# A change to a kernel

A Trainium2 kernel in raw Bass. Each change is traced through the code before it is run; then its result is given, and at the end why.

## The inputs

From the reference program:

~~~python
kernel_name = 'mk_seq_preln_d1_jaxref_r8_c625b3'
~~~

The reference program's inputs, by name, type and shape:

~~~text
L0_attn_x: float32 [4, 1024, 256]
L0_attn_Wqa: float32 [256, 64]
L0_attn_Wqb: float32 [64, 3072]
L0_attn_Wkva: float32 [256, 128]
L0_attn_Wkvb: float32 [64, 4096]
L0_attn_Wout: float32 [2048, 256]
L0_ffn_gate_w: float32 [64, 256]
L0_ffn_mask_up_w: float32 [8, 256, 8]
L0_ffn_gate_proj_w: float32 [8, 176, 256]
L0_ffn_up_proj_w: float32 [8, 176, 256]
L0_ffn_down_proj_w: float32 [8, 256, 176]
L0_ffn_inv_map: int32 [8, 8]
~~~

## The kernel

This version passes the check below. Parts that the changes do not touch are left out, as marked.

~~~python
import numpy as np
import concourse.bass as bass
from concourse import mybir
from contextlib import ExitStack
F32 = mybir.dt.float32
F32R = mybir.dt.float32r
BF16 = mybir.dt.bfloat16
I32 = mybir.dt.int32
ALU = mybir.AluOpType
ACT = mybir.ActivationFunctionType
AX = mybir.AxisListType
B, N, D = 4, 1024, 256
H, NOPE, VD, ROPE = 16, 128, 128, 64
QH = NOPE + ROPE
RANK = 64
P = 128
KC = D // P
NT = N // P
PAIRS = H // 2
SCALE = 1.0 / np.sqrt(QH)
EPS = 1e-5
NEG = -3.0e38
G, GS, I, E, TOPK = 8, 8, 176, 64, 8
GI = G * I
MC = GI // P
GU = 2 * I
QC = 512
# ... lines 28 to 36 left out
def mm(nc, out, lhsT, rhs, start, stop):
    return nc.tensor.matmul(out, lhsT, rhs, start=start, stop=stop, skip_group_check=True)
# ... lines 39 to 44 left out
def vector_waits(nc, spots, semaphore, value):
    nc.vector.wait_ge(semaphore, value)
    nc.vector.memset(spots.next(), 0.0)
def attention_weights(nc, t, ins):
    with ExitStack() as ctx:
        def sb(name, shape, dt=F32):
            return ctx.enter_context(nc.sbuf_tensor(name, shape, dt))
        def sem(name):
            return ctx.enter_context(nc.semaphore(name))
# ... lines 54 to 61 left out
        ps = ctx.enter_context(nc.psum_tensor("wps", [P, 8, 512], F32))
# ... lines 63 to 133 left out
        def _(dve):
# ... lines 135 to 153 left out
            for h in range(H):
                r = 64 * (h % 2)
                dve.wait_ge(prod_h, h + 1)
                cols = wq[:, h // 2, 0, h % 2, 64:128]
# ... lines 158 to 162 left out
def attention(nc, t, ins):
    with ExitStack() as ctx:
        def sb(name, shape, dt=F32):
            return ctx.enter_context(nc.sbuf_tensor(name, shape, dt))
        def sem(name):
            return ctx.enter_context(nc.semaphore(name))
# ... lines 169 to 181 left out
        stats, aggr = sb("stats", [P, NT, 6]), sb("aggr", [P, NT, 2])
        vareps, std, rstd = sb("vareps", [P, NT]), sb("std", [P, NT]), sb("rstd", [P, NT])
        spot_v = Spots(sb("spot_v", [1, 64]))
        xn = psb[:, 0, 0:NT * D].rearrange("p (t d) -> p t d", t=NT)
        banks = ctx.enter_context(nc.psum_tensor("aps", [P, 8, 512], F32))
# ... lines 187 to 189 left out
        x_loaded, x_stored = sem("x_loaded"), sem("x_stored")
        zeroed = sem("v_zeroed")
        st1, st2, st3, st4, st5 = (sem("stats_done"), sem("aggr_done"), sem("vareps_done"), sem("std_done"),
                                   sem("rstd_done"))
        xn_ready = sem("xn_ready")
        xT_ps, xT_h, xT_l = sem("xT_ps"), sem("xT_h"), sem("xT_l")
# ... lines 196 to 211 left out
        x2_v = t.x2_dram.rearrange("b (t p) d -> b p t d", p=P)
# ... lines 213 to 233 left out
        def plan(g):
# ... lines 235 to 239 left out
            rest = xs[2:]
# ... lines 241 to 253 left out
        def _(sp):
            with sp.Fori(0, B) as b:
                sp.wait_ge(x_stored, b * 16 + 1)
                sp.dma_start(xb[:], x_v[bass.ds(b, 1)].rearrange("a p t d -> (a p) t d")).then_inc(x_loaded, 16)
                sp.dma_start(wqs[:].bitcast(F32), t.wq_dram[0]).then_inc(wq_loaded, 16)
                with sp.Fori(0, PAIRS) as r:
                    sp.wait_ge(q_ps, b * Q_BATCH + r * 4 + 4)
                    sp.dma_start(wqs[:].bitcast(F32), t.wq_dram[bass.ds(r + 1, 1)].rearrange("a p l h c -> (a p) l h c"))\
                        .then_inc(wq_loaded, 16)
                sp.wait_ge(q_ps, b * Q_BATCH + Q_BATCH)
                sp.wait_ge(x2_ready, b * NT + NT)
                sp.dma_start(x2_v[bass.ds(b, 1)].rearrange("a p t d -> (a p) t d"), xb[:]).then_inc(x_stored, 16)
            sp.wait_ge(x_stored, 16 * B + 1)
        @block.tensor
        def _(pe):
            with pe.Fori(0, B) as b:
                for n in range(4):
                    k, g = n // 2, n % 2
                    pe.wait_ge(xn_ready, b * NT + 4 * (g + 1))
# ... lines 273 to 275 left out
                    last.then_inc(xT_ps, 1)
                pe.wait_ge(xT_l, b * 4 + 4)
# ... lines 278 to 283 left out
                for c in range(NC2):
                    project(banks[:, 4 + c, :], t.wqa, slice(0, P), c).then_inc(xq_ps, 1)
                for c in range(NC2):
                    kb = (6, 0)[c]
                    project(banks[:, kb, :], t.wk, slice(0, P), c)
                    project(banks[0:64, kb + 1, :], t.wk, slice(P, 192), c).then_inc(k_ps, 1)
                for g in range(2):
                    for i in range(4):
                        tok = slice((4 * g + i) * P, (4 * g + i + 1) * P)
# ... lines 293 to 298 left out
                def q_job(slot, q, base):
                    a, c = UNITS[q % 4]
                    if q % 4 == 0:
                        pe.wait_ge(wq_loaded, base)
# ... lines 303 to 308 left out
                def s_job(slot, v, j, qbase):
# ... lines 310 to 313 left out
                    tok = slice((4 * c + j) * P, (4 * c + j + 1) * P)
# ... lines 315 to 323 left out
                    mm(nc, sps[:, slot, i, m - P:m], t.ident_b[:], t.mask_b[:], False, True).then_inc(s_ready, 1)
# ... lines 325 to 344 left out
                with pe.Fori(0, PAIRS) as r:
# ... lines 346 to 360 left out
                    def pv_job(n):
# ... lines 362 to 367 left out
                        cols = slice(64, 192) if a == 0 else slice(0, P)
# ... lines 369 to 396 left out
                for pr in range(PAIRS):
                    pe.wait_ge(ol_rdy, b * PAIRS + pr + 1)
                    for i in range(NT):
                        tok = slice(i * P, (i + 1) * P)
# ... lines 401 to 408 left out
        def _(act):
            with act.Fori(0, B) as b:
                act.wait_ge(st3, b + 1)
                nc.scalar.activation(std[:], vareps[:], ACT.Sqrt).then_inc(st4, 1)
                for n in range(4):
                    k, g = n // 2, n % 2
                    act.wait_ge(xT_ps, b * 4 + n + 1)
                    nc.scalar.copy(qh[:, k, g * QC:(g + 1) * QC], banks[:, n, :]).then_inc(xT_h, 1)
                for c in range(NC2):
                    act.wait_ge(xq_ps, b * 2 + c + 1)
                    nc.scalar.copy(xq[:, c * QC:(c + 1) * QC], banks[:, 4 + c, :]).then_inc(xq_h, 1)
# ... lines 420 to 425 left out
                for c in range(NC2):
                    cols = slice(c * QC, (c + 1) * QC)
                    act.wait_ge(k_add, b * 2 + c + 1)
                    nc.scalar.copy(kTh[:, cols], rot1[:, c, :]).then_inc(k_high, 1)
                def q_high_job(q, qbase):
                    a, c = UNITS[q % 4]
                    act.wait_ge(q_add, qbase + q + 1)
                    nc.scalar.copy(qh[:, a, c * QC:(c + 1) * QC], rot1[:, q % 2, :]).then_inc(q_high, 1)
# ... lines 434 to 447 left out
                with act.Fori(0, PAIRS) as r:
# ... lines 449 to 452 left out
                    def high_job(n):
# ... lines 454 to 456 left out
                        nc.scalar.copy(pTh[:, n % 3, s:QC], tps[:, n % 3, s:QC]).then_inc(t_high, 1)
                    def l_job(c):
                        act.wait_ge(l_ps, obase + c + 2)
                        slot = BSLOT[("l", c, 0)]
                        nc.scalar.copy(linv_b[:, c, :], sps[:, slot, 0, :]).then_inc(l_sb, 1)
                    late = []
                    for g in range(4):
                        due = []
# ... lines 465 to 484 left out
                for pr in range(PAIRS):
                    if pr >= 2:
                        act.wait_ge(y_used, b * (PAIRS - 1) + pr - 1)
                    nc.scalar.copy(qh[:, pr % 2, :], osb[:, pr, :]).then_inc(oh_rdy, 1)
        @block.vector
        def _(dve):
            nc.vector.memset(spot_v.tensor[:], 0.0).then_inc(x_stored, 1)
# ... lines 492 to 497 left out
            with dve.Fori(0, B) as b:
                dve.wait_ge(x_loaded, b * 16 + 16)
                for i in range(NT):
                    nc.vector.bn_stats(stats[:, i, :], xb[:, i, :]).then_inc(st1, 1)
                vector_waits(nc, spot_v, st1, b * NT + NT)
                for i in range(NT):
                    nc.vector.bn_aggr(aggr[:, i, :], stats[:, i, :]).then_inc(st2, 1)
                dve.wait_ge(st2, b * NT + NT)
                nc.vector.tensor_scalar(vareps[:], aggr[:, :, 1], EPS, None, ALU.add).then_inc(st3, 1)
                dve.wait_ge(st4, b + 1)
                nc.vector.reciprocal(rstd[:], std[:]).then_inc(st5, 1)
                dve.wait_ge(st5, b + 1)
                for i in range(NT):
                    nc.vector.tensor_scalar(xn[:, i, :], xb[:, i, :], aggr[:, i, 0:1], rstd[:, i:i + 1],
                                            ALU.subtract, ALU.mult).then_inc(xn_ready, 1)
                for n in range(4):
                    k, g = n // 2, n % 2
                    dve.wait_ge(xT_h, b * 4 + n + 1)
                    cols = slice(g * QC, (g + 1) * QC)
                    nc.vector.tensor_tensor(ql[:, k, cols], banks[:, n, :], qh[:, k, cols].bitcast(F32),
                                            ALU.subtract).then_inc(xT_l, 1)
                for c in range(NC2):
                    cols = slice(c * QC, (c + 1) * QC)
                    dve.wait_ge(xq_h, b * 2 + c + 1)
                    nc.vector.tensor_tensor(xq[64:128, cols], banks[64:128, 4 + c, :], xq[64:128, cols].bitcast(F32),
                                            ALU.subtract).then_inc(xq_rdy, 1)
                for c in range(NC2):
                    cols = slice(c * QC, (c + 1) * QC)
# ... lines 526 to 528 left out
                    nc.vector.tensor_tensor(rot2[:, c, :], banks[0:64, kb + 1, :], t.sinT[:, cols],
                                            ALU.mult).then_inc(k_rot, 1)
                for g in range(2):
                    dve.wait_ge(v_h, b * 2 + g + 1)
                    nc.vector.tensor_tensor(vl[:, 4 * g:4 * g + 4, 64:128],
                                            banks[:, 2 + g, 0:256].rearrange("p (t c) -> p t c", t=4),
                                            vh[:, 4 * g:4 * g + 4, 64:128].bitcast(F32), ALU.subtract).then_inc(v_rdy, 1)
                def max_job(v, j, sbase):
# ... lines 537 to 539 left out
                    nc.vector.tensor_reduce(out=nmax[:, v % 2, j:j + 1],
                                            in_=sps[:, slot, :, :].rearrange("p b n -> p (b n)")[:, 0:PW[c][j]],
                                            axis=AX.X, op=ALU.max, negate=True).then_inc(m_ready, 1)
                def inv_job(v, sbase, rep=None):
# ... lines 544 to 546 left out
                    nc.vector.reciprocal(linv[:, v % 2, :], lsum[:, v % 2, :]).then_inc(l_inv, 1)
                def rot_job(slot, q, qbase):
                    c = UNITS[q % 4][1]
                    cols = slice(c * QC, (c + 1) * QC)
# ... lines 551 to 554 left out
                    nc.vector.tensor_tensor(rot2[:, q % 2, :], sps[0:64, slot, 1, :], t.sinT[:, cols],
                                            ALU.mult).then_inc(q_rot, 1)
# ... lines 557 to 564 left out
                with dve.Fori(0, PAIRS) as r:
# ... lines 566 to 570 left out
                    def low_job(n):
                        s = t_cols(n)
                        dve.wait_ge(t_high, tbase + n + 1)
                        nc.vector.tensor_tensor(pTl[:, n % 3, s:QC], tps[:, n % 3, s:QC],
                                                pTh[:, n % 3, s:QC].bitcast(F32), ALU.subtract).then_inc(t_low, 1)
                    def o_job(c):
                        dve.wait_ge(pv_done, tbase + sum(TU[:2 * c + 2]) + 3)
                        dve.wait_ge(l_sb, obase + c + 1)
                        nc.vector.tensor_tensor(osb[:, bass.ds(r, 1), c * QC:(c + 1) * QC]
                                                .rearrange("p a n -> p (a n)"),
                                                ops, linv_b[:, c, :], ALU.mult).then_inc(o_sb, 1)
# ... lines 582 to 597 left out
                for pr in range(PAIRS):
                    dve.wait_ge(oh_rdy, b * PAIRS + pr + 1)
                    nc.vector.tensor_tensor(ql[:, pr % 2, :], osb[:, pr, :], qh[:, pr % 2, :].bitcast(F32),
                                            ALU.subtract).then_inc(ol_rdy, 1)
                for i in range(NT):
                    dve.wait_ge(y_ready, b * NT + i + 1)
                    nc.vector.tensor_tensor(xb[:, i, :], banks[:, i, 0:D], xb[:, i, :], ALU.add).then_inc(x2_ready, 1)
        @block.gpsimd
        def _(pool):
            def split(buf, oh, ol, added, high, done, n):
# ... lines 608 to 610 left out
                nc.gpsimd.tensor_tensor(ol, rot1[:, buf, :], oh.bitcast(F32), ALU.subtract).then_inc(done, 1)
            nc.gpsimd.memset(ones[:], 1.0).then_inc(l_rep, 1)
            pool.wait_ge(l_rep, 1)
            with pool.Fori(0, B) as b:
                for c in range(NC2):
                    pool.wait_ge(k_rot, b * 2 + c + 1)
                    cols = slice(c * QC, (c + 1) * QC)
                    split(c, kTh[:, cols], kTl[:, cols], k_add, k_high, k_rdy, b * 2 + c)
                def split_job(q, qbase):
                    a, c = UNITS[q % 4]
                    cols = slice(c * QC, (c + 1) * QC)
# ... lines 622 to 625 left out
                with pool.Fori(0, PAIRS) as r:
                    qbase = pool.snap(b * Q_BATCH + r * 4)
                    ubase = pool.snap(b * (PAIRS * 4 + 1) + r * 4)
                    def rep_job(u):
# ... lines 630 to 633 left out
                        nc.gpsimd.tensor_tensor(lrep[:, :, 64 * a:64 * a + 64],
                                                linv[:, u % 2, :].unsqueeze(2).to_broadcast([P, 4, 64]),
                                                ones[:].unsqueeze(2).to_broadcast([P, 4, 64]), ALU.mult)\
                            .then_inc(l_rep, 1)
                    rbase_o = pool.snap(b * (PAIRS * 2) + r * 2 + 1)
                    rep_job(0)
                    rep_job(1)
                    rep_job(2)
                    for q in range(4, 7):
                        split_job(q, qbase)
                    rep_job(3)
# ... lines 645 to 650 stand in the diff
        def sem(name):
            return ctx.enter_context(nc.semaphore(name))
        raw = sb("f_raw", [P, 3, MC * D])
        wth, wtl = sb("wth", [P, KC, 2 * GI], F32R), sb("wtl", [P, KC, 2 * GI], F32R)
        dh, dl = sb("dh", [P, MC, D], F32R), sb("dl", [P, MC, D], F32R)
        mu_raw, mu4 = sb("mu_raw", [P, KC, G, GS]), sb("mu4", [P, KC, G, 32])
        mwh, mwl = sb("mwh", [P, GU], F32R), sb("mwl", [P, GU])
        mw = sb("mw", [P, G, GU], F32R)
        gw_raw = sb("gw_raw", [E, D])
        gwh, gwl = sb("gwh", [P, KC, E], F32R), sb("gwl", [P, KC, E], F32R)
        hl_mask, eid = sb("hl_mask", [P, 2]), sb("eid", [P, 2])
        words = ins["inv_map"].shape[0] // E
        inv_raw = sb("inv_raw", [P, words * E], I32)
# ... lines 664 to 680 stand in the diff
        act_sb = sb("act_sb", [P, 2, GI])
        aTh, aTl = sb("aTh", [P, 2, MC, P], F32R), sb("aTl", [P, 2, MC, P], F32R)
        banks = ctx.enter_context(nc.psum_tensor("fps", [P, 8, 512], F32))
# ... lines 684 to 690 stand in the diff
        wT_ps, wT_sb, fl_ps, fl_sub, fl_exp = (sem("wselT_ps"), sem("wselT_sb"), sem("flat_ps"), sem("flat_shifted"),
                                               sem("flat_exp"))
        soft_rdy, sT_ps, sT_rdy = sem("soft_ready"), sem("sT_ps"), sem("sT_ready")
        gu_ps, silu_done, a_ready = sem("gate_up_ps"), sem("silu_done"), sem("a_ready")
        aT_ps, aT_h, aT_l, y_ps, o_ready = sem("aT_ps"), sem("aT_high"), sem("aT_low"), sem("y_ps"), sem("out_ready")
        block = ctx.enter_context(nc.Block())
        LOADS = 4 + G + 4 + G
        x2_v = t.x2_dram.rearrange("b (t p) d -> b p t d", p=P)
        out_v = out.rearrange("b (t p) d -> b p t d", p=P)
        raw_w = raw[:].rearrange("p w (m d) -> p w m d", m=MC)
        raw_d = raw[:, 2, :].rearrange("p (k c) -> p k c", k=KC)
        WJOBS = [("w", w, k, m, min(4, MC - m)) for w in range(2) for k in range(KC) for m in range(0, MC, 4)]
        WJOBS += [("d", 0, 0, m, min(2, MC - m)) for m in range(0, MC, 2)]
        WJOBS += [("r", 0, 0, 0, KC)]
        def w_dest(job, hi):
            kind, w, k, m, n = job
            if kind == "w":
                return (wth if hi else wtl)[:, k, w * GI + m * P:w * GI + (m + n) * P]
            if kind == "d":
                return (dh if hi else dl)[:, m:m + n, :].rearrange("p m d -> p (m d)")
            return (gwh if hi else gwl)[:].rearrange("p k e -> p (k e)")
        def w_bank(j):
# ... lines 713 to 718 stand in the diff
                sp.dma_start(raw_w[:, w], ins[name].rearrange("g i d -> (g i) d").rearrange("(m p) d -> p m d", p=P))\
                    .then_inc(loaded, 16)
            for g in range(G):
                sp.dma_start(raw_d[:, :, g * I:(g + 1) * I],
                             ins["down_proj_w"][g].rearrange("(k p) i -> p k i", p=P)).then_inc(loaded, 16)
                sp.dma_start(mu_raw[:, :, g, :],
                             ins["mask_up_w"][g].rearrange("(k p) i -> p k i", p=P)).then_inc(loaded, 16)
            sp.dma_start(gw_raw[:], ins["gate_w"]).then_inc(loaded, 16)
# ... lines 727 to 740 stand in the diff
            pe.wait_ge(loaded, N_LOADED)
            for j, (kind, w, k, m, n) in enumerate(WJOBS):
                if j >= 6:
                    pe.wait_ge(w_l, j - 5)
                if kind == "w":
                    for i in range(n):
                        last = nc.tensor.transpose(banks[:, j % 6, i * P:(i + 1) * P],
                                                   raw_w[:, w, m + i, k * P:(k + 1) * P], t.ident[:])
                elif kind == "d":
                    for i in range(n):
                        for kk in range(KC):
                            last = nc.tensor.transpose(banks[:, j % 6, i * D + kk * P:i * D + (kk + 1) * P],
# ... lines 753 to 760 left out
            for q in range(2):
                for gg in range(4):
                    g = 4 * q + gg
                    n = 0
                    for k in range(KC):
                        for part in (wth, wtl):
                            rhs = part[:, k, :].bitcast(F32).rearrange("p (w c) -> p w c", w=2)[:, :, g * I:(g + 1) * I]
                            last = mm(nc, banks[32 * gg:32 * gg + 32, 6 + q, 0:GU].rearrange("p (w c) -> p w c", w=2),
# ... lines 769 to 816 stand in the diff
                    mm(nc, ps, sT[:, g // 4, tok], mw[:, g, :], True, False)
                    for k in range(KC):
                        for j, (x, w) in enumerate(((xTh, wth), (xTh, wtl), (xTl, wth))):
                            last = mm(nc, ps2, x[:, k, tok], cols(w, k), False, k == KC - 1 and j == 2)
                    last.then_inc(gu_ps, 1)
                def transposes(i):
                    pe.wait_ge(a_ready, b * (NT * G) + (i + 1) * G)
# ... lines 824 to 830 left out
                def down(i):
                    if i >= 1:
                        pe.wait_ge(o_ready, b * NT + i)
                    pe.wait_ge(aT_l, b * (NT * 3) + 3 * i + 3)
                    for m in range(MC):
                        for j, (a, w) in enumerate(((aTh, dh), (aTh, dl), (aTl, dh))):
                            last = mm(nc, banks[:, 7, 0:D], a[:, i % 2, m, :], w[:, m, :],
                                      m == 0 and j == 0, m == MC - 1 and j == 2)
                    last.then_inc(y_ps, 1)
                for i in range(NT + 1):
                    for g in range(G):
                        if i < NT:
                            gate_up(i, g)
                        if i >= 1 and g == 2:
# ... lines 845 to 850 stand in the diff
                act.wait_ge(w_ps, j + 1)
                nc.scalar.copy(w_dest(job, True), w_bank(j)).then_inc(w_h, 1)
            for q in range(2):
                act.wait_ge(mw_ps, q + 1)
# ... lines 855 to 877 stand in the diff
                        if i >= 2 and q == 0:
                            act.wait_ge(y_ps, b * NT + i - 1)
                        n = min(4, MC - 4 * q)
                        nc.scalar.copy(aTh[:, i % 2, 4 * q:4 * q + n, :].rearrange("p m n -> p (m n)"),
                                       banks[:, 4 + q, 0:n * P]).then_inc(aT_h, 1)
# ... lines 883 to 899 stand in the diff
            nc.vector.tensor_scalar(inv_n[:], inv_f[:], 0.0, float(E), ALU.is_lt, ALU.mult).then_inc(chain, 1)
            dve.wait_ge(chain, 2)
            nc.vector.tensor_tensor(inv_f[:], inv_f[:], inv_n[:], ALU.add).then_inc(chain, 1)
            dve.wait_ge(chain, 3)
            for h in range(2):
                nc.vector.tensor_scalar(onehot[:, h, :], inv_f[:], eid[:, h:h + 1], None, ALU.is_equal)
            for j, job in enumerate(WJOBS):
                dve.wait_ge(w_h, j + 1)
                nc.vector.tensor_tensor(w_dest(job, False), w_bank(j), w_dest(job, True).bitcast(F32),
                                        ALU.subtract).then_inc(w_l, 1)
            for q in range(2):
                dve.wait_ge(mw_h, q + 1)
                nc.vector.tensor_tensor(mwl[:], banks[:, 6 + q, 0:GU], mwh[:].bitcast(F32), ALU.subtract).then_inc(chain, 1)
                dve.wait_ge(chain, 4 + 2 * q)
                nc.vector.tensor_scalar(mwl[:], mwl[:], hl_mask[:, 1:2], None, ALU.mult).then_inc(chain, 1)
                dve.wait_ge(chain, 5 + 2 * q)
                for gg in range(4):
                    rows = slice(32 * gg, 32 * gg + 32)
                    last = nc.vector.scalar_tensor_tensor(out=mw[rows, 4 * q + gg, :], in0=mwh[rows, :].bitcast(F32),
                                                          scalar=hl_mask[rows, 0:1], in1=mwl[rows, :],
# ... lines 920 to 992 stand in the diff
                        n = min(4, MC - 4 * q)
                        nc.vector.tensor_tensor(aTl[:, i % 2, 4 * q:4 * q + n, :].rearrange("p m n -> p (m n)"),
                                                banks[:, 4 + q, 0:n * P],
                                                aTh[:, i % 2, 4 * q:4 * q + n, :].rearrange("p m n -> p (m n)").bitcast(F32),
                                                ALU.subtract).then_inc(aT_l, 1)
# ... lines 998 to 1006 stand in the diff
                            low(i - 1)
                        if i >= 1 and g == 7:
# ... lines 1009 to 1014 stand in the diff
    with ExitStack() as ctx:
        t = Shared()
        t.wq_dram = nc.dram_tensor("wq_scratch", [PAIRS + 1, P, 2, 2, 192], F32, kind="Internal").ap()
        t.x2_dram = nc.dram_tensor("x2_scratch", [B, N, D], F32, kind="Internal").ap()
        t.ident = ctx.enter_context(nc.sbuf_tensor("ident", [P, P], F32))
        with ExitStack() as at:
            def sb(name, shape, dt=F32):
                return at.enter_context(nc.sbuf_tensor(name, shape, dt))
            t.ident_b, t.mask_b = sb("ident_b", [P, P], BF16), sb("mask_b", [P, P], BF16)
            t.cosT, t.sinT = sb("cosT", [P, N]), sb("sinT", [64, N])
            t.wk = sb("wk", [P, 2, KC, 192], F32R)
# ... lines 1026 to 1063 left out
~~~

## The check

Each version is built for the chip and then run in the instruction-level simulator with its race detector on. The run must end, and the outputs must be finite and agree with the reference within bounds. A version can fail by a data race, a semaphore race, a deadlock, NaN or inf, wrong values, a read of memory that it has not written, or a refusal by the build. The simulator fills memory that was never written with NaN and refuses most reads of bytes that still belong to an earlier tile.

## Change 1, to the kernel above

~~~diff
--- before.py
+++ after.py
@@ -645,6 +645,7 @@
                     split_job(7, qbase)
 def ffn(nc, t, ins, out):
     NG = B
+    HT, HN = NT // 2, N // 2
     with ExitStack() as ctx:
         def sb(name, shape, dt=F32):
             return ctx.enter_context(nc.sbuf_tensor(name, shape, dt))
@@ -664,17 +665,17 @@
         inv_f, inv_n, onehot = sb("inv_f", [P, E]), sb("inv_n", [P, E]), sb("onehot", [P, 2, E])
         x2 = sb("x2", [P, NT, D])
         spot_v = Spots(sb("f_spot_v", [1, 64]))
-        xn = raw[:, 0, 0:NT * D].rearrange("p (t d) -> p t d", t=NT)
+        xn = raw[:, 0, 0:HT * D].rearrange("p (t d) -> p t d", t=HT)
         xTh, xTl = sb("f_xTh", [P, KC, N], F32R), sb("f_xTl", [P, KC, N], F32R)
-        stats, aggr = sb("f_stats", [P, NT, 6]), sb("f_aggr", [P, NT, 2])
-        vareps, std, rstd = sb("f_vareps", [P, NT]), sb("f_std", [P, NT]), sb("f_rstd", [P, NT])
-        r1, r8 = sb("r1", [P, NT]), sb("r8", [P, NT * G])
-        lg, sc, rest, wsel = (raw[:, 1, n * NT * E:(n + 1) * NT * E].rearrange("p (t e) -> p t e", t=NT)
+        stats, aggr = sb("f_stats", [P, HT, 6]), sb("f_aggr", [P, HT, 2])
+        vareps, std, rstd = sb("f_vareps", [P, HT]), sb("f_std", [P, HT]), sb("f_rstd", [P, HT])
+        r1, r8 = sb("r1", [P, HT]), sb("r8", [P, HT * G])
+        lg, sc, rest, wsel = (raw[:, 1, n * HT * E:(n + 1) * HT * E].rearrange("p (t e) -> p t e", t=HT)
                               for n in range(4))
-        top = sb("top", [P, NT, 8])
-        wselT = sb("wselT", [P, 4, P])
-        soft_h = sb("soft_h", [P, NT * G, GS], F32R)
-        sst = raw[:, 2, 0:NT * G * 32].rearrange("p (m s) -> p m s", s=32)
+        top = sb("top", [P, HT, 8])
+        wselT = sb("wselT", [P, 2, P])
+        soft_h = sb("soft_h", [P, HT * G, GS], F32R)
+        sst = raw[:, 2, 0:HT * G * 32].rearrange("p (m s) -> p m s", s=32)
         sT = sb("sT", [P, 2, N], F32R)
         mass = sb("mass", [P, NT, G])
         sg = sb("sg", [P, 4, I])
@@ -684,7 +685,8 @@
         loaded, chain = sem("f_loaded"), sem("f_dve_chain")
         w_ps, w_h, w_l = sem("f_w_ps"), sem("f_w_high"), sem("f_w_low")
         mu_rdy, mw_ps, mw_h, mw_rdy = sem("mu_ready"), sem("mw_ps"), sem("mw_high"), sem("mw_ready")
-        x_loaded, x_stored = sem("f_x_loaded"), sem("f_x_stored")
+        x_loaded = [sem(f"f_x_loaded_{h}") for h in range(2)]
+        x_stored = sem("f_x_stored")
         st1, st2, st3, st4 = sem("f_stats_done"), sem("f_aggr_done"), sem("f_vareps_done"), sem("f_std_done")
         xn_ready, xT_ps, xT_h, xT_l = sem("f_xn_ready"), sem("f_xT_ps"), sem("f_xT_h"), sem("f_xT_l")
         lg_ps, lg_sub, lg_exp, w_sel = sem("logits_ps"), sem("logits_shifted"), sem("logits_exp"), sem("w_selected")
@@ -713,6 +715,13 @@
             kind, _, _, _, n = WJOBS[j]
             width = n * (P if kind == "w" else D if kind == "d" else E)
             return banks[:, j % 6, 0:width]
+        WINDOW = (4, 42)
+        PE_AT = {5: 0, 7: 1, 9: 2, 16: 3, 18: 4, 23: 5, 25: 6}
+        ACT_AT = {2: 0, 5: 1, 7: 2, 11: 3, 16: 4, 20: 5, 23: 6, 25: 7}
+        DVE_AT = {0: 0, 1: 1, 3: 2, 5: 3, 7: 4, 10: 5, 12: 6, 13: 7, 14: 8, 18: 9, 19: 10, 21: 11, 22: 12}
+        def due(at, n, h):
+            return at.get(n - WINDOW[1 - h])
+        assert WINDOW[0] + max(ACT_AT) < HT * G and WINDOW[1] + max(ACT_AT) < (NT + 1) * G
         @block.sync
         def _(sp):
             for w, name in ((0, "gate_proj_w"), (1, "up_proj_w")):
@@ -727,14 +736,24 @@
             sp.dma_start(hl_mask[:], ins["hl_mask"]).then_inc(loaded, 16)
             sp.dma_start(eid[:], ins["eid"]).then_inc(loaded, 16)
             sp.dma_start(inv_raw[:], ins["inv_map"].partition_broadcast(P)).then_inc(loaded, 16)
-            with sp.Fori(0, NG) as b:
-                sp.wait_ge(x_stored, b * (16 * NT) + 1)
-                sp.dma_start(x2[:], x2_v[bass.ds(b, 1)].rearrange("a p t d -> (a p) t d")).then_inc(x_loaded, 16)
-                for i in range(NT):
-                    sp.wait_ge(o_ready, b * NT + i + 1)
-                    sp.dma_start(out_v[bass.ds(b, 1), :, i, :].rearrange("a p d -> (a p) d"), x2[:, i, :])\
-                        .then_inc(x_stored, 16)
-            sp.wait_ge(x_stored, B * 16 * NT + 1)
+            def load(b, h):
+                sp.dma_start(x2[:, HT * h:HT * (h + 1), :],
+                             x2_v[bass.ds(b, 1), :, HT * h:HT * (h + 1), :].rearrange("a p t d -> (a p) t d"))\
+                    .then_inc(x_loaded[h], 16)
+            def store(b, h):
+                sp.wait_ge(o_ready, b * NT + HT * (h + 1))
+                sp.dma_start(out_v[bass.ds(b, 1), :, HT * h:HT * (h + 1), :].rearrange("a p t d -> (a p) t d"),
+                             x2[:, HT * h:HT * (h + 1), :]).then_inc(x_stored, 16)
+            load(0, 0)
+            load(0, 1)
+            with sp.Fori(0, NG - 1) as b:
+                for h in range(2):
+                    store(b, h)
+                    sp.wait_ge(x_stored, b * 32 + 16 * (h + 1))
+                    load(b + 1, h)
+            for h in range(2):
+                store(NG - 1, h)
+            sp.wait_ge(x_stored, 32 * NG)
         N_LOADED = 16 * (2 + 2 * G + 4)
         @block.tensor
         def _(pe):
@@ -769,48 +788,58 @@
                                       mu4[:, k, g, :], rhs, n == 0, n == 3)
                             n += 1
                 last.then_inc(mw_ps, 1)
-            with pe.Fori(0, NG) as b:
-                for n in range(4):
-                    k, g = n // 2, n % 2
-                    pe.wait_ge(xn_ready, b * NT + 4 * (g + 1))
-                    for i in range(4):
-                        last = nc.tensor.transpose(banks[:, n, i * P:(i + 1) * P],
-                                                   xn[:, 4 * g + i, k * P:(k + 1) * P], t.ident[:])
+            pe.wait_ge(mw_rdy, 2)
+            def router(b, h, part):
+                H = 2 * b + h
+                bank = banks[:, 3, :]
+                if part in (0, 1):
+                    k = part
+                    if k == 0:
+                        pe.wait_ge(xn_ready, H * HT + HT)
+                    else:
+                        pe.wait_ge(xT_l, H * 2 + 1)
+                    for i in range(HT):
+                        last = nc.tensor.transpose(bank[:, i * P:(i + 1) * P], xn[:, i, k * P:(k + 1) * P], t.ident[:])
                     last.then_inc(xT_ps, 1)
-                pe.wait_ge(xT_l, b * 4 + 4)
-                for i in range(NT):
-                    tok = slice(i * P, (i + 1) * P)
-                    for k in range(KC):
-                        for n, (x, w) in enumerate(((xTh, gwh), (xTh, gwl), (xTl, gwh))):
-                            last = mm(nc, banks[:, 4, i * E:(i + 1) * E], x[:, k, tok], w[:, k, :],
-                                      k == 0 and n == 0, k == KC - 1 and n == 2)
-                last.then_inc(lg_ps, 1)
-                pe.wait_ge(w_sel, b + 1)
-                for i in range(4):
-                    last = nc.tensor.transpose(banks[:, 5, i * P:(i + 1) * P],
-                                               wsel[:, 2 * i:2 * i + 2, :].rearrange("p t e -> p (t e)"), t.ident[:])
-                last.then_inc(wT_ps, 1)
-                pe.wait_ge(wT_sb, b + 1)
-                for i in range(NT):
-                    last = mm(nc, banks[:, 6, i * E:(i + 1) * E], wselT[:, i // 2, :], onehot[:, i % 2, :], True, True)
-                last.then_inc(fl_ps, 1)
-                pe.wait_ge(soft_rdy, b * 4 + 4)
-                for n in range(4):
-                    q, hh = n // 2, n % 2
-                    for i in range(4):
-                        tile = 4 * hh + i
-                        src = sst[:, tile * G + 4 * q:tile * G + 4 * q + 4, :].rearrange("p g s -> p (g s)")
-                        last = nc.tensor.transpose(banks[:, (7, 0, 1, 2)[n], i * P:(i + 1) * P], src, t.ident[:])
+                elif part == 2:
+                    pe.wait_ge(xT_l, H * 2 + 2)
+                    for i in range(HT):
+                        tok = slice(h * HN + i * P, h * HN + (i + 1) * P)
+                        for k in range(KC):
+                            for n, (x, w) in enumerate(((xTh, gwh), (xTh, gwl), (xTl, gwh))):
+                                last = mm(nc, bank[:, i * E:(i + 1) * E], x[:, k, tok], w[:, k, :],
+                                          k == 0 and n == 0, k == KC - 1 and n == 2)
+                    last.then_inc(lg_ps, 1)
+                elif part == 3:
+                    pe.wait_ge(w_sel, H + 1)
+                    for i in range(HT // 2):
+                        last = nc.tensor.transpose(bank[:, i * P:(i + 1) * P],
+                                                   wsel[:, 2 * i:2 * i + 2, :].rearrange("p t e -> p (t e)"), t.ident[:])
+                    last.then_inc(wT_ps, 1)
+                elif part == 4:
+                    pe.wait_ge(wT_sb, H + 1)
+                    for i in range(HT):
+                        last = mm(nc, bank[:, i * E:(i + 1) * E], wselT[:, i // 2, :], onehot[:, i % 2, :], True, True)
+                    last.then_inc(fl_ps, 1)
+                elif part in (5, 6):
+                    q = part - 5
+                    if q == 0:
+                        pe.wait_ge(soft_rdy, H * 4 + 4)
+                    else:
+                        pe.wait_ge(sT_rdy, H * 2 + 1)
+                    for i in range(HT):
+                        src = sst[:, i * G + 4 * q:i * G + 4 * q + 4, :].rearrange("p g s -> p (g s)")
+                        last = nc.tensor.transpose(bank[:, i * P:(i + 1) * P], src, t.ident[:])
                     last.then_inc(sT_ps, 1)
-                pe.wait_ge(sT_rdy, b * 4 + 4)
-                if True:
-                    pe.wait_ge(mw_rdy, 2)
+            def group(b, more):
                 def gate_up(i, g):
                     n = i * G + g
-                    if n >= 4:
-                        pe.wait_ge(a_ready, b * (NT * G) + n - 3)
+                    if i % HT == 0 and g == 0:
+                        pe.wait_ge(sT_rdy, b * 4 + 2 * (i // HT) + 2)
+                    if n >= 3:
+                        pe.wait_ge(a_ready, b * (NT * G) + n - 2)
                     tok = slice(i * P, (i + 1) * P)
-                    ps = banks[:, g % 4, 0:GU]
+                    ps = banks[:, n % 3, 0:GU]
                     ps2 = ps.rearrange("p (w c) -> p w c", w=2)
                     def cols(w, k):
                         return w[:, k, :].rearrange("p (w c) -> p w c", w=2)[:, :, g * I:(g + 1) * I]
@@ -845,6 +874,13 @@
                             transposes(i - 1)
                         if i >= 1 and g == 5:
                             down(i - 1)
+                        for h in range(0 if more else 1, 2):
+                            router(b + 1 - h, h, due(PE_AT, i * G + g, h))
+            for part in range(7):
+                router(0, 0, part)
+            with pe.Fori(0, NG - 1) as b:
+                group(b, True)
+            group(NG - 1, False)
         @block.scalar
         def _(act):
             for j, job in enumerate(WJOBS):
@@ -855,23 +891,29 @@
                 if q >= 1:
                     act.wait_ge(mw_rdy, q)
                 nc.scalar.copy(mwh[:], banks[:, 6 + q, 0:GU]).then_inc(mw_h, 1)
-            with act.Fori(0, NG) as b:
-                act.wait_ge(st3, b + 1)
-                nc.scalar.activation(std[:], vareps[:], ACT.Sqrt).then_inc(st4, 1)
-                for n in range(4):
-                    k, g = n // 2, n % 2
-                    act.wait_ge(xT_ps, b * 4 + n + 1)
-                    nc.scalar.copy(xTh[:, k, g * QC:(g + 1) * QC], banks[:, n, :]).then_inc(xT_h, 1)
-                act.wait_ge(lg_sub, b + 1)
-                nc.scalar.activation(sc, lg, ACT.Exp).then_inc(lg_exp, 1)
-                act.wait_ge(wT_ps, b + 1)
-                nc.scalar.copy(wselT[:].rearrange("p a n -> p (a n)"), banks[:, 5, :]).then_inc(wT_sb, 1)
-                act.wait_ge(fl_sub, b + 1)
-                nc.scalar.activation(sc, lg, ACT.Exp).then_inc(fl_exp, 1)
-                for n in range(4):
-                    q, hh = n // 2, n % 2
-                    act.wait_ge(sT_ps, b * 4 + n + 1)
-                    nc.scalar.copy(sT[:, q, hh * QC:(hh + 1) * QC], banks[:, (7, 0, 1, 2)[n], :]).then_inc(sT_rdy, 1)
+            def router(b, h, part):
+                H = 2 * b + h
+                bank = banks[:, 3, :]
+                cols = slice(h * HN, (h + 1) * HN)
+                if part == 0:
+                    act.wait_ge(st3, H + 1)
+                    nc.scalar.activation(std[:], vareps[:], ACT.Sqrt).then_inc(st4, 1)
+                elif part in (1, 2):
+                    act.wait_ge(xT_ps, H * 2 + part)
+                    nc.scalar.copy(xTh[:, part - 1, cols], bank).then_inc(xT_h, 1)
+                elif part == 3:
+                    act.wait_ge(lg_sub, H + 1)
+                    nc.scalar.activation(sc, lg, ACT.Exp).then_inc(lg_exp, 1)
+                elif part == 4:
+                    act.wait_ge(wT_ps, H + 1)
+                    nc.scalar.copy(wselT[:].rearrange("p a n -> p (a n)"), bank[:, 0:HT // 2 * P]).then_inc(wT_sb, 1)
+                elif part == 5:
+                    act.wait_ge(fl_sub, H + 1)
+                    nc.scalar.activation(sc, lg, ACT.Exp).then_inc(fl_exp, 1)
+                elif part in (6, 7):
+                    act.wait_ge(sT_ps, H * 2 + part - 5)
+                    nc.scalar.copy(sT[:, part - 6, cols], bank).then_inc(sT_rdy, 1)
+            def group(b, more):
                 def high(i):
                     for q in range(3):
                         act.wait_ge(aT_ps, b * (NT * 3) + 3 * i + q + 1)
@@ -883,17 +925,25 @@
                 for i in range(NT + 1):
                     for g in range(G):
                         if i < NT:
-                            act.wait_ge(gu_ps, b * (NT * G) + i * G + g + 1)
-                            nc.scalar.activation(sg[:, g % 4, :], banks[:, g % 4, 0:I], ACT.Silu)\
+                            n = i * G + g
+                            act.wait_ge(gu_ps, b * (NT * G) + n + 1)
+                            nc.scalar.activation(sg[:, g % 4, :], banks[:, n % 3, 0:I], ACT.Silu)\
                                 .then_inc(silu_done, 1)
                         if i >= 1 and g == 2:
                             high(i - 1)
+                        for h in range(0 if more else 1, 2):
+                            router(b + 1 - h, h, due(ACT_AT, i * G + g, h))
+            for part in range(8):
+                router(0, 0, part)
+            with act.Fori(0, NG - 1) as b:
+                group(b, True)
+            group(NG - 1, False)
         @block.vector
         def _(dve):
             dve.wait_ge(loaded, N_LOADED)
             for c in range(4):
                 nc.vector.tensor_copy(mu4[:, :, :, c * GS:(c + 1) * GS], mu_raw[:]).then_inc(mu_rdy, 1)
-            nc.vector.memset(spot_v.tensor[:], 0.0).then_inc(x_stored, 1)
+            nc.vector.memset(spot_v.tensor[:], 0.0)
             nc.vector.memset(mw[:].bitcast(F32), 0.0)
             nc.vector.tensor_copy(inv_f[:], inv_raw[:].rearrange("p (e w) -> p e w", w=words)[:, :, 0]).then_inc(chain, 1)
             dve.wait_ge(chain, 1)
@@ -920,73 +970,92 @@
                                                           op0=ALU.mult, op1=ALU.add)
                 last.then_inc(mw_rdy, 1)
             CH0, CHB = 7, 13
-            with dve.Fori(0, NG) as b:
-                base = dve.snap(b * CHB)
-                count = [0]
+            def router(b, h, part):
+                H = 2 * b + h
+                bank = banks[:, 3, :]
+                tiles = slice(HT * h, HT * (h + 1))
+                done = {2: 0, 5: 1, 6: 2, 7: 5, 8: 6, 9: 7, 10: 8, 11: 10}
+                count = [done.get(part, 0)]
                 def step(ins_, wait=dve.wait_ge):
                     count[0] += 1
                     ins_.then_inc(chain, 1)
-                    wait(chain, base + CH0 + count[0])
+                    wait(chain, H * CHB + CH0 + count[0])
                 def apart(semaphore, value):
                     vector_waits(nc, spot_v, semaphore, value)
-                dve.wait_ge(x_loaded, b * 16 + 16)
-                for i in range(NT):
-                    nc.vector.bn_stats(stats[:, i, :], x2[:, i, :]).then_inc(st1, 1)
-                vector_waits(nc, spot_v, st1, b * NT + NT)
-                for i in range(NT):
-                    nc.vector.bn_aggr(aggr[:, i, :], stats[:, i, :]).then_inc(st2, 1)
-                dve.wait_ge(st2, b * NT + NT)
-                nc.vector.tensor_scalar(vareps[:], aggr[:, :, 1], EPS, None, ALU.add).then_inc(st3, 1)
-                dve.wait_ge(st4, b + 1)
-                step(nc.vector.reciprocal(rstd[:], std[:]))
-                for i in range(NT):
-                    nc.vector.tensor_scalar(xn[:, i, :], x2[:, i, :], aggr[:, i, 0:1], rstd[:, i:i + 1],
-                                            ALU.subtract, ALU.mult).then_inc(xn_ready, 1)
-                for n in range(4):
-                    k, g = n // 2, n % 2
-                    dve.wait_ge(xT_h, b * 4 + n + 1)
-                    cols = slice(g * QC, (g + 1) * QC)
-                    nc.vector.tensor_tensor(xTl[:, k, cols], banks[:, n, :], xTh[:, k, cols].bitcast(F32),
+                if part == 0:
+                    dve.wait_ge(x_loaded[h], b * 16 + 16)
+                    for i in range(HT):
+                        nc.vector.bn_stats(stats[:, i, :], x2[:, HT * h + i, :]).then_inc(st1, 1)
+                elif part == 1:
+                    vector_waits(nc, spot_v, st1, H * HT + HT)
+                    for i in range(HT):
+                        nc.vector.bn_aggr(aggr[:, i, :], stats[:, i, :]).then_inc(st2, 1)
+                    dve.wait_ge(st2, H * HT + HT)
+                    nc.vector.tensor_scalar(vareps[:], aggr[:, :, 1], EPS, None, ALU.add).then_inc(st3, 1)
+                elif part == 2:
+                    dve.wait_ge(st4, H + 1)
+                    step(nc.vector.reciprocal(rstd[:], std[:]))
+                    for i in range(HT):
+                        nc.vector.tensor_scalar(xn[:, i, :], x2[:, HT * h + i, :], aggr[:, i, 0:1], rstd[:, i:i + 1],
+                                                ALU.subtract, ALU.mult).then_inc(xn_ready, 1)
+                elif part in (3, 4):
+                    k, cols = part - 3, slice(h * HN, (h + 1) * HN)
+                    dve.wait_ge(xT_h, H * 2 + k + 1)
+                    nc.vector.tensor_tensor(xTl[:, k, cols], bank, xTh[:, k, cols].bitcast(F32),
                                             ALU.subtract).then_inc(xT_l, 1)
-                dve.wait_ge(lg_ps, b + 1)
-                lg_v = banks[:, 4, :].rearrange("p (t e) -> p t e", t=NT)
-                step(nc.vector.tensor_reduce(out=r1[:], in_=lg_v, axis=AX.X, op=ALU.max))
-                nc.vector.tensor_tensor(lg, lg_v, r1[:].unsqueeze(2).to_broadcast([P, NT, E]), ALU.subtract)\
-                    .then_inc(lg_sub, 1)
-                dve.wait_ge(lg_exp, b + 1)
-                step(nc.vector.tensor_reduce(out=r1[:], in_=sc, axis=AX.X, op=ALU.add))
-                step(nc.vector.reciprocal(r1[:], r1[:]))
-                step(nc.vector.tensor_tensor(sc, sc, r1[:].unsqueeze(2).to_broadcast([P, NT, E]), ALU.mult), apart)
-                for i in range(NT):
-                    last = nc.vector.max(out=top[:, i, :], in_=sc[:, i, :])
-                step(last, apart)
-                for i in range(NT):
-                    last = nc.vector.match_replace(out=rest[:, i, :], in_to_replace=top[:, i, :], in_values=sc[:, i, :],
-                                                   imm_value=0.0)
-                step(last)
-                nc.vector.tensor_tensor(wsel, sc, rest, ALU.subtract).then_inc(w_sel, 1)
-                dve.wait_ge(fl_ps, b + 1)
-                fl = banks[:, 6, :].rearrange("p (m s) -> p m s", s=GS)
-                lgf = lg.rearrange("p t (g s) -> p (t g) s", s=GS)
-                scf = sc.rearrange("p t (g s) -> p (t g) s", s=GS)
-                nc.vector.tensor_reduce(out=mass[:].rearrange("p t g -> p (t g)"), in_=fl, axis=AX.X, op=ALU.add)
-                step(nc.vector.tensor_scalar(lgf, fl, 0.0, -1.0e9, ALU.is_equal, ALU.mult))
-                step(nc.vector.tensor_tensor(lgf, fl, lgf, ALU.add))
-                step(nc.vector.tensor_reduce(out=r8[:], in_=lgf, axis=AX.X, op=ALU.max))
-                nc.vector.tensor_tensor(lgf, lgf, r8[:].unsqueeze(2).to_broadcast([P, NT * G, GS]), ALU.subtract)\
-                    .then_inc(fl_sub, 1)
-                dve.wait_ge(fl_exp, b + 1)
-                step(nc.vector.tensor_reduce(out=r8[:], in_=scf, axis=AX.X, op=ALU.add))
-                step(nc.vector.reciprocal(r8[:], r8[:]))
-                step(nc.vector.tensor_tensor(scf, scf, r8[:].unsqueeze(2).to_broadcast([P, NT * G, GS]), ALU.mult))
-                assert count[0] == CHB, count
-                nc.vector.tensor_copy(soft_h[:], scf).then_inc(soft_rdy, 1)
-                dve.wait_ge(soft_rdy, b * 4 + 1)
-                nc.vector.tensor_copy(sst.rearrange("p m (r h s) -> p m r h s", r=2, h=2)[:, :, :, 0, :],
-                                      soft_h[:].bitcast(F32).unsqueeze(2).to_broadcast([P, NT * G, 2, GS])).then_inc(soft_rdy, 1)
-                for r in range(2):
-                    nc.vector.tensor_tensor(sst[:, :, (2 * r + 1) * GS:(2 * r + 2) * GS], scf, soft_h[:].bitcast(F32),
-                                            ALU.subtract).then_inc(soft_rdy, 1)
+                elif part == 5:
+                    dve.wait_ge(lg_ps, H + 1)
+                    lg_v = bank[:, 0:HT * E].rearrange("p (t e) -> p t e", t=HT)
+                    step(nc.vector.tensor_reduce(out=r1[:], in_=lg_v, axis=AX.X, op=ALU.max))
+                    nc.vector.tensor_tensor(lg, lg_v, r1[:].unsqueeze(2).to_broadcast([P, HT, E]), ALU.subtract)\
+                        .then_inc(lg_sub, 1)
+                elif part == 6:
+                    dve.wait_ge(lg_exp, H + 1)
+                    step(nc.vector.tensor_reduce(out=r1[:], in_=sc, axis=AX.X, op=ALU.add))
+                    step(nc.vector.reciprocal(r1[:], r1[:]))
+                    step(nc.vector.tensor_tensor(sc, sc, r1[:].unsqueeze(2).to_broadcast([P, HT, E]), ALU.mult), apart)
+                elif part == 7:
+                    for i in range(HT):
+                        last = nc.vector.max(out=top[:, i, :], in_=sc[:, i, :])
+                    step(last, apart)
+                elif part == 8:
+                    for i in range(HT):
+                        last = nc.vector.match_replace(out=rest[:, i, :], in_to_replace=top[:, i, :],
+                                                       in_values=sc[:, i, :], imm_value=0.0)
+                    step(last)
+                    nc.vector.tensor_tensor(wsel, sc, rest, ALU.subtract).then_inc(w_sel, 1)
+                elif part in (9, 10, 11):
+                    fl = bank[:, 0:HT * E].rearrange("p (m s) -> p m s", s=GS)
+                    lgf = lg.rearrange("p t (g s) -> p (t g) s", s=GS)
+                    scf = sc.rearrange("p t (g s) -> p (t g) s", s=GS)
+                    if part == 9:
+                        dve.wait_ge(fl_ps, H + 1)
+                        nc.vector.tensor_reduce(out=mass[:, tiles, :].rearrange("p t g -> p (t g)"), in_=fl,
+                                                axis=AX.X, op=ALU.add)
+                        step(nc.vector.tensor_scalar(lgf, fl, 0.0, -1.0e9, ALU.is_equal, ALU.mult))
+                    elif part == 10:
+                        step(nc.vector.tensor_tensor(lgf, fl, lgf, ALU.add))
+                        step(nc.vector.tensor_reduce(out=r8[:], in_=lgf, axis=AX.X, op=ALU.max))
+                        nc.vector.tensor_tensor(lgf, lgf, r8[:].unsqueeze(2).to_broadcast([P, HT * G, GS]),
+                                                ALU.subtract).then_inc(fl_sub, 1)
+                    else:
+                        dve.wait_ge(fl_exp, H + 1)
+                        step(nc.vector.tensor_reduce(out=r8[:], in_=scf, axis=AX.X, op=ALU.add))
+                        step(nc.vector.reciprocal(r8[:], r8[:]))
+                        step(nc.vector.tensor_tensor(scf, scf, r8[:].unsqueeze(2).to_broadcast([P, HT * G, GS]),
+                                                     ALU.mult))
+                        assert count[0] == CHB, count
+                elif part == 12:
+                    scf = sc.rearrange("p t (g s) -> p (t g) s", s=GS)
+                    nc.vector.tensor_copy(soft_h[:], scf).then_inc(soft_rdy, 1)
+                    dve.wait_ge(soft_rdy, H * 4 + 1)
+                    nc.vector.tensor_copy(sst.rearrange("p m (r h s) -> p m r h s", r=2, h=2)[:, :, :, 0, :],
+                                          soft_h[:].bitcast(F32).unsqueeze(2).to_broadcast([P, HT * G, 2, GS]))\
+                        .then_inc(soft_rdy, 1)
+                    for r in range(2):
+                        nc.vector.tensor_tensor(sst[:, :, (2 * r + 1) * GS:(2 * r + 2) * GS], scf,
+                                                soft_h[:].bitcast(F32), ALU.subtract).then_inc(soft_rdy, 1)
+            def group(b, more):
                 def low(i):
                     for q in range(3):
                         dve.wait_ge(aT_h, b * (NT * 3) + 3 * i + q + 1)
@@ -998,9 +1067,10 @@
                 for i in range(NT + 1):
                     for g in range(G):
                         if i < NT:
-                            dve.wait_ge(silu_done, b * (NT * G) + i * G + g + 1)
+                            n = i * G + g
+                            dve.wait_ge(silu_done, b * (NT * G) + n + 1)
                             nc.vector.scalar_tensor_tensor(out=act_sb[:, i % 2, g * I:(g + 1) * I],
-                                                           in0=banks[:, g % 4, I:GU], scalar=mass[:, i, g:g + 1],
+                                                           in0=banks[:, n % 3, I:GU], scalar=mass[:, i, g:g + 1],
                                                            in1=sg[:, g % 4, :], op0=ALU.mult, op1=ALU.mult)\
                                 .then_inc(a_ready, 1)
                         if i >= 1 and g == 2:
@@ -1009,6 +1079,13 @@
                             dve.wait_ge(y_ps, b * NT + i)
                             nc.vector.tensor_tensor(x2[:, i - 1, :], banks[:, 7, 0:D], x2[:, i - 1, :], ALU.add)\
                                 .then_inc(o_ready, 1)
+                        for h in range(0 if more else 1, 2):
+                            router(b + 1 - h, h, due(DVE_AT, i * G + g, h))
+            for part in range(13):
+                router(0, 0, part)
+            with dve.Fori(0, NG - 1) as b:
+                group(b, True)
+            group(NG - 1, False)
 class Shared:
     pass
 def build(nc, ins, out):
~~~

### Trace

1. Hunks in order.
   - `HT, HN = 4, 512`.
   - `xn`, `stats`, `aggr`, `lg/sc/rest/wsel`, `top`, `wselT`, `soft_h`, `sst` shrink to half a batch. `xTh`, `xTl`, `sT`, `mass`, `x2` stay whole.
   - `x_loaded` becomes two semaphores.
   - `WINDOW`, `PE_AT`, `ACT_AT`, `DVE_AT`, `due` are added.
   - Sync: half loads and half stores, with a peeled last batch.
   - PE: `router` parts 0 to 6 on bank 3; `gate_up` moves to banks `n % 3` with a lag of three.
   - ACT: `router` parts 0 to 7; Silu reads bank `n % 3`.
   - DVE: `router` parts 0 to 12 with a `done` table for `chain`; the memset loses its `x_stored` increment.
   - All three engines: half 0 of batch 0 runs first, then groups carry routers inside their 72 positions.

2. Schedule numbers. `at.get(n - WINDOW[1 - h])` gives h=1 an offset of 4 and h=0 an offset of 42. `router(b + 1 - h, h, ...)` is therefore half 1 of batch b at positions 4 to 29, and half 0 of batch b+1 at 42 to 67. The asserts hold: 29 < 32 and 67 < 72. H runs 0, 1, 2, ... in program order, and the windows never overlap. The last group calls h=1 only, so H ends at 7. A part of None matches no branch, and `done.get(None, 0)` is 0.

3. Can the interleaving block in a circle? Offsets in dependency order:
   - DVE 0 and 1 (statistics, `st3`), ACT 2 (`st4`), DVE 3 (`xn_ready`).
   - PE 5, ACT 5, DVE 5 (`xT_l`); PE 7, ACT 7, DVE 7; PE 9 (`lg_ps`).
   - DVE 10 (`lg_sub`), ACT 11 (`lg_exp`), DVE 12, 13, 14 (`w_sel`).
   - PE 16, ACT 16 (`wT_sb`), PE 18 (`fl_ps`).
   - DVE 18, 19 (`fl_sub`), ACT 20 (`fl_exp`), DVE 21, 22 (`soft_rdy`).
   - PE 23, ACT 23, PE 25, ACT 25.

   Every producer sits at an equal or earlier position. At an equal position the order is PE, ACT, DVE, with no wait going back. The ordinary waits point the same way: `gate_up` n needs `a_ready` for n-3, `transposes(i-1)` at g=2 needs position 8i-1, `down` at g=5 needs `low` at g=2, and the DVE add at g=7 needs `down`. At position 13 PE runs `down(0)` and then part 2; its inputs come from DVE positions 10 and 11. No cycle.

4. Bank 3. PE part 1 waits `xT_l >= 2H+1`, after ACT and DVE have read part 0's transposes. Part 2 waits `2H+2`. Part 3 waits `w_sel`, after both DVE logit reads. Part 4 waits `wT_sb`; part 5 waits `soft_rdy >= 4H+4`, after the `fl` reads of DVE parts 9 and 10; part 6 waits `sT_rdy >= 2H+1`. What protects ACT's last read from the next half's part 0? `gate_up` waits `sT_rdy >= 4b + 2*(i // HT) + 2`: at n=32 that is 4b+4, before PE position 47, and at n=0 of the next group 4(b+1)+2, before position 9. ACT and DVE never read the transposes of parts 0 and 1 in bank 3 together, since DVE waits `xT_h`. At the start, bank 3's weight jobs precede `mw_rdy >= 2`.

   Each logit group finishes before the next `start` in that bank. The Trainium skill's PSUM page says such a start clears bits, not data, so finished columns survive.

5. Three gate/up banks. At n=3 the wait is `a_ready >= 64b+1`, meaning n=0 is consumed; in general n-2 covers n-3. 64 is not a multiple of 3: n=63 used bank 0 and the next group's n=0 uses bank 0 without a wait. `transposes(7)` at position 66 has already waited for `a_ready` 64(b+1), so it is free. `sg[:, g % 4]` needs n-4 consumed, and `gu_ps` for n implies n-3. Suspicion closed.

6. Removing the router between groups drops implied ordering. Bank 7 in `down(0)` of batch b+1 has no `o_ready` wait. But `transposes(0)` waits eight `a_ready` increments of that batch, and these follow the last add on DVE's FIFO queue; the aT wait inside `down(0)` lies later still. Banks 4 to 6 at the new `transposes(0)` are free because `down(7)` waited `aT_l >= 24b+24`. `aTh` slot 0 was read by `down(6)`, and `high(0)` waits `aT_ps` from a later PE transpose; the TensorE page states that matmuls complete in program order. Part of `transposes` is left out, but this argument does not need it.

7. Half buffers and early overwrites. Half 0 of `xTh` for b+1 is written from position 47; its readers are n<32, and ACT waits `xT_ps` issued after them. `xTl` follows `xT_h`. `sT` half 0 is written at 65 and 67, equally after n=31. `mass` tiles 0 to 3 are rewritten at DVE position 60, read at positions below 32; tiles 4 to 7 are written at 22 and first read at 32, with a `step` wait on a later instruction between. `wselT`: the next ACT write follows the next `wT_ps`, after PE part 4. `sst`: the next DVE part 12 follows an `fl_ps` wait issued after PE part 6. `sc`: ACT overwrites only after `lg_sub` or `fl_sub`, which follow DVE's reads; `lg` is protected by `lg_exp` and `fl_exp`.

8. `x2` and DMA. `store(b, 0)` waits `o_ready >= 8b+4`, DVE position 39; then `x_stored >= 32b+16`; then `load(b + 1, 0)`, needed by DVE at position 42 through `x_loaded[0] >= 16(b+1)+16`. Half 1 stores after position 71 and is needed at position 4 of the next group. Could one count be met by two DMAs? Each `x_loaded[h]` has one load in flight, because the next is issued only after DVE consumed the former. `x_stored` has one store in flight except the final two, where only the full 128 is waited for. The initial loads need no gate: `x2` has no earlier reader in this stage, and attention's sync stream waits `x_stored >= 16 * B + 1` for the DRAM contents. The seed increment and its `+ 1` waits vanish together in this stage.

9. Counts. `chain` starts at 7 (three for the map, four for `mw`). Steps per part: 2 has 1, 5 has 1, 6 has 3, 7 has 1, 8 has 1, 9 has 1, 10 has 2, 11 has 3. Prefixes are 0, 1, 2, 5, 6, 7, 8, 10, total 13, exactly `done` and `CHB`. `st1`, `st2`, `xn_ready` rise 4 per half, `xT_*`, `sT_ps` and `sT_rdy` 2, `soft_rdy` 4; the waits match.

10. Shapes. Four transposes fill 512 columns; `wselT` is 2·128 against `bank[:, 0:256]`; `fl` is 32 by 8, matching `mass[:, tiles, :]` and `r8`. `sst` slices are 4·32=128 wide. `xn` takes 1024 of raw's 2816 columns. Weight reads of `raw` precede `w_l`, hence DVE part 2. SBUF use shrinks. Traced `vector_waits` calls in this stage are 3 per router over four routers, 12 against 64 spots; the class itself is left out. The new `2 * b + h` puts the loop value on the right of the product, a small unseen dependency on the builder.

11. No fault was found. The riskiest access is the next half's router writing bank 3 and the half columns while gate/up work is in flight. It is closed by `pe.wait_ge(sT_rdy, b * 4 + 2 * (i // HT) + 2)` and by disjoint windows. The forecast is a pass, with residual risk in unseen lines.

Verdict before the run: it passes the check (chance of passing: 87 in 100).

### Result

The version passed the check.

## Why change 1 passed

A near version failed with a semaphore race:

~~~text
SemaphoreRace: DVE (I-5480) waits for semaphore $164 f_x_loaded >= 16, which can be met by SP (I-2278) (incremented it to 16) and also by SP (I-2279) (incremented it to 32): on hardware the wait may pass after either.
~~~

From that version to this one:

~~~diff
--- before.py
+++ after.py
@@ -686,5 +686,6 @@
         w_ps, w_h, w_l = sem("f_w_ps"), sem("f_w_high"), sem("f_w_low")
         mu_rdy, mw_ps, mw_h, mw_rdy = sem("mu_ready"), sem("mw_ps"), sem("mw_high"), sem("mw_ready")
-        x_loaded, x_stored = sem("f_x_loaded"), sem("f_x_stored")
+        x_loaded = [sem(f"f_x_loaded_{h}") for h in range(2)]
+        x_stored = sem("f_x_stored")
         st1, st2, st3, st4 = sem("f_stats_done"), sem("f_aggr_done"), sem("f_vareps_done"), sem("f_std_done")
         xn_ready, xT_ps, xT_h, xT_l = sem("f_xn_ready"), sem("f_xT_ps"), sem("f_xT_h"), sem("f_xT_l")
@@ -739,5 +740,5 @@
                 sp.dma_start(x2[:, HT * h:HT * (h + 1), :],
                              x2_v[bass.ds(b, 1), :, HT * h:HT * (h + 1), :].rearrange("a p t d -> (a p) t d"))\
-                    .then_inc(x_loaded, 16)
+                    .then_inc(x_loaded[h], 16)
             def store(b, h):
                 sp.wait_ge(o_ready, b * NT + HT * (h + 1))
@@ -983,5 +984,5 @@
                     vector_waits(nc, spot_v, semaphore, value)
                 if part == 0:
-                    dve.wait_ge(x_loaded, H * 16 + 16)
+                    dve.wait_ge(x_loaded[h], b * 16 + 16)
                     for i in range(HT):
                         nc.vector.bn_stats(stats[:, i, :], x2[:, HT * h + i, :]).then_inc(st1, 1)
~~~

The place where this rewrite could most easily break is the pair of opening loads. `load(0, 0)` and `load(0, 1)` are issued back to back on SP with nothing between them, so two DMAs are in flight at once.

With `x_loaded = [sem(f"f_x_loaded_{h}") for h in range(2)]` each half counts on its own semaphore, and `dve.wait_ge(x_loaded[h], b * 16 + 16)` can be met only by the load of that half. The next load on the same semaphore comes after `store(b, h)`, whose `o_ready` wait puts it behind DVE's use of the earlier load.

The near version put both loads on one semaphore and waited `H * 16 + 16`. For H = 0 that is 16. The message names that wait, `f_x_loaded >= 16`, and two SP increments, I-2278 to 16 and I-2279 to 32; these are likely the two opening loads. Either could meet the wait.

The rule is in the message and in the Trainium skill's DMA page: in-flight DMAs that share a semaphore can fill each other's count, and giving each in-flight slot its own avoids that. On a chip the statistics could then read half 0 of `x2` before it had fully landed; that was not run.

The trace in hindsight. Step 8 decided it: it asked whether two DMAs could meet one count and answered "Each `x_loaded[h]` has one load in flight", which is exactly what the near version lacked. The chain prefixes 0, 1, 2, 5, 6, 7, 8, 10 with total 13 recount correctly, as do the 12 `vector_waits` calls. Steps 6 and 10 touched left-out lines in `transposes` and the spot class; the pass settles, for the simulator only, the doubts about the spots and `2 * b + h`.

To carry over. When a single load is split into two that are in flight together, check that each has its own completion semaphore, that the wait counts both, or that the second's increments are ordered after the wait on the first or after the first's increments.
